# A change to a kernel

A Trainium2 kernel in raw Bass. Each change is traced through the code before it is run; then its result is given, and at the end why.

## The inputs

From the reference program:

~~~python
kernel_name = 'mk_flamingo_gated_d4_seqx_r8_a27d3c'
~~~

The reference program's inputs, by name, type and shape:

~~~text
x: float32 [32, 128, 128]
ctx_1024: float32 [32, 128, 128]
mask_BxSxS2_ff0: float32 [32, 128, 128]
mask_BxS2_ik0: int32 [32, 128]
g_xattn: float32 [4]
g_ffn: float32 [4]
L0_xattn_wq: float32 [128, 128]
L0_xattn_bq: float32 [128]
L0_xattn_wk: float32 [128, 128]
L0_xattn_bk: float32 [128]
L0_xattn_wv: float32 [128, 128]
L0_xattn_bv: float32 [128]
L0_xattn_wo: float32 [128, 128]
L0_xattn_bo: float32 [128]
L0_ffn_w1: float32 [512, 128]
L0_ffn_w2: float32 [128, 512]
L1_ffn_w_gate: float32 [512, 128]
L1_ffn_w_up: float32 [512, 128]
L1_ffn_w_down: float32 [128, 512]
L2_xattn_w_q: float32 [128, 128]
L2_xattn_w_kv: float32 [128, 16]
L2_xattn_w_concat: float32 [128, 128]
L2_ffn_switch_w: float32 [128, 8]
L2_ffn_switch_b: float32 [8]
L2_ffn_w1: float32 [8, 128, 512]
L2_ffn_b1: float32 [8, 512]
L2_ffn_w2: float32 [8, 512, 128]
L2_ffn_b2: float32 [8, 128]
L3_xattn_WQ: float32 [128, 128]
L3_xattn_WK: float32 [128, 128]
L3_xattn_WV: float32 [128, 128]
L3_xattn_WO: float32 [128, 128]
L3_ffn_W_exp: float32 [128, 512]
L3_ffn_b_exp: float32 [512]
L3_ffn_up_weights: float32 [9, 256, 2, 2]
L3_ffn_up_bias: float32 [512]
L3_ffn_down_weights: float32 [9, 256, 2, 2]
L3_ffn_W_con: float32 [512, 128]
L3_ffn_b_con: float32 [128]
L3_ffn_down_bias: float32 [128]
~~~

## The kernel

This version passes the check below. Parts that the changes do not touch are left out, as marked.

~~~python
from contextlib import ExitStack
import concourse.bass as bass
from concourse import mybir
ALU = mybir.AluOpType
ACT = mybir.ActivationFunctionType
AX = mybir.AxisListType
F32 = mybir.dt.float32
BF16 = mybir.dt.bfloat16
F16 = mybir.dt.float16
I32 = mybir.dt.int32
P = 128
NT = 32
NH, DH = 16, 8
NG, HG = 4, 4
NPART = 3
HR = 32
QT = 4
NQ = NT // QT
NP = NT // 2
HID = 512
NC = HID // P
NE = 8
NS = NT + NE
GC = 8
STAGES = 9
EPS = 1e-5
MAGIC = 1.5 * 2.0 ** 23
HALF_ZERO = 1536.0
TO_HALF = MAGIC + 0x6600
QMAX = 127.0
NEG = -1e9
SCORE_SCALE = DH ** -0.5
L1_SCALE = P ** -0.5
LOOP_FROM = 4
LAST_PHASE = "F3"
ORDER = ["L0", "F0", "L1", "F1", "L2", "F2", "L3", "F3"]
def gated_layers(nc, A, out, q_scratch, v_scratch, o_scratch, slot_in, slot_out):
    phases = ORDER[:ORDER.index(LAST_PHASE) + 1]
    ctx = ExitStack()
    with ctx:
        def sb(name, shape, dt=F32):
            return ctx.enter_context(nc.sbuf_tensor(name, shape, dt))
        def sem(name):
            return ctx.enter_context(nc.semaphore(name))
        bank_pair = [ctx.enter_context(nc.psum_tensor(f"bank{2 * i}{2 * i + 1}", [P, 2, 512], F32)) for i in range(4)]
# ... lines 46 to 121 left out
        ctx_one = sb("ctx_one", [P, 2, P])
        xn_quad = sb("xn_quad", [P, QT, P])
        xnT_quad = sb("xnT_quad", [P, QT * P])
        head_of = sb("head_of", [P, NH])
        one_head = sb("one_head", [P, HG])
        max_row = sb("max_row", [P, HG])
        VALS = 2 * QT
        VW = 32
# ... lines 130 to 143 left out
        hidT_bf = hid_bf_space[:, 2 * HID:4 * HID].rearrange("p (b f) -> p b f", b=2)
        xq = o_heads_space[:, :].rearrange("p (n d) -> p n d", d=P)
        xqT_bf = sb("xqT_bf", [P, 2, 2 * P], BF16)
        bit_hid = hid_space.rearrange("p (n f) -> p n f", f=HID)
        bit_gate = q_one[:, 1, 0:2, :].rearrange("p n f -> p (n f)").rearrange("p (n f) -> p n f", f=HID)
        bit_hidT = hid_bf_space[:, 4 * HID:8 * HID].rearrange("p (b f) -> p b f", b=2)
        small = sb("small", [P, 2, 20])
        route_m = sb("route_m", [P, 3, NT])
        expert_no = sb("expert_no", [P, NE])
# ... lines 153 to 163 left out
        def shared_name(name):
            phase, _, signal = name.partition("_")
            if phase in ("F0", "F1"):
                return "bit_" + signal, (phase == "F1" and signal != "hm") * NT
            return name, 0
        def S(name):
            name = shared_name(name)[0]
            if name not in s:
                s[name] = sem(name)
            return s[name]
        def wait(eng, name, value):
            if not isinstance(value, int) or value > 0:
                eng.wait_ge(S(name), value + shared_name(name)[1])
                if not isinstance(value, int) and eng.engine in (nc.sync.engine, nc.gpsimd.engine):
                    eng.sem_inc(S("sp_passed" if eng.engine == nc.sync.engine else "pool_passed"), 1)
        def up_to(value, most):
            return min(value, most) if isinstance(value, int) else value
        def live(u, n=NT):
            return not isinstance(u, int) or 0 <= u < n
        def each_tile(eng, body, lead=1, tail=1, n=NT, loop_from=LOOP_FROM):
            for t in range(-lead, loop_from):
                body(t, t % 2)
            loop_to = n - max(2, 2 * ((lead + 1) // 2))
            with eng.Fori(loop_from, loop_to - 1, 2) as i:
                body(i, 0)
                body(i + 1, 1)
            for t in range(loop_to, n + tail):
                body(t, t % 2)
        def tile_of(buf, t):
            return buf[:, bass.ds(t * P, P)]
        def column(buf, t):
            return buf[:, bass.ds(t, 1)]
        def over_blocks(ap, n):
            return ap.unsqueeze(1).broadcast_to([ap.shape[0], n, ap.shape[1]])
        ATT = {"L0": dict(number=0, gate=0, lag=4), "L2": dict(number=1, gate=2, lag=2),
               "L3": dict(number=2, gate=3, lag=2)}
        STATS_BEFORE = {"L0": 1, "L2": 5, "L3": 7}
        X_LEAD = 10
        def iterations(lag):
            return range(-X_LEAD, NT + lag)
        def quad(t, lead):
            return (t + lead) // QT if (t + lead) % QT == 0 and 0 <= t + lead < NT else None
        def past(eng, name, n):
            if n > 0:
                eng.wait_ge(S(name), n)
        def bit_pairs(layer):
            return NP if layer == "F1" else 0
        def low_halves(ap):
            return ap.bitcast(F16).rearrange("p (f two) -> p two f", two=2)[:, 0, :]
        SET_IDENT, SET_VALS = 5, 9
        block = ctx.enter_context(nc.Block())
        @block.sync
        def _(sp):
# ... lines 217 to 230 left out
            def l0_rows():
                for t in iterations(ATT["L0"]["lag"]):
# ... lines 233 to 245 left out
                    if c is not None:
                        past(sp, "t_xt", c)
                        sp.dma_start(xn_quad[:, :, :].rearrange("i j (h d) -> i (j h) d", d=DH),
                                     q_scratch[QT * c:QT * c + QT].rearrange("u h i d -> i (u h) d")
                                     ).then_inc(S(f"L0_q{c % 2}"), 16)
# ... lines 251 to 272 left out
            sp.dma_start(moe_w2[:, :, :, :].rearrange("p e c d -> p (e c) d"),
                         A["L2_ffn_w2"].rearrange("e (c p) d -> p (e c) d", p=P)).then_inc(S("w_exp"), 16)
            if "F1" in phases:
                sp.wait_ge(S("wq_ready"), 2)
                for i, name in enumerate(("L1_ffn_w_gate", "L1_ffn_w_up")):
# ... lines 278 to 284 left out
            if "F2" in phases:
# ... lines 286 to 299 left out
                each_tile(sp, slots, lead=2, n=NS // 2)
            done = {"L0": "L0_res", "F0": "F0_res", "L1": "L1_res", "F1": "F1_res", "L2": "L2_res",
                    "F2": "B_res", "L3": "L3_res", "F3": "F3_res"}[LAST_PHASE]
            before = 0
            if LAST_PHASE in ("L0", "L2", "L3"):
                done, before = "t_res", NT * ATT[LAST_PHASE]["number"]
            def store(t, p):
                u = t - 1
                if live(u):
                    wait(sp, done, u + 1 + before)
                    sp.dma_start(out[bass.ds(u, 1)].rearrange("u s d -> (u s) d"),
                                 tile_of(x, u)).then_inc(S("stored"), 16)
# ... lines 312 to 314 left out
        def _(pool):
            n_set = 0
            def const(ins):
                nonlocal n_set
                n_set += 1
                ins.then_inc(S("pool_set"), 1)
            def settle():
                pool.wait_ge(S("pool_set"), n_set)
# ... lines 323 to 332 left out
            settle()
            const(pool.memset(vals[:, :, :, DH:DH + 1], 1.0))
            const(pool.memset(nmax_parts[:, :, :], 0.0))
            const(pool.memset(ones_bf[:, :], 1.0))
            settle()
            assert n_set == SET_VALS
            pool.memset(future_add, 0.0).then_inc(S("fut"), 1)
            pool.wait_ge(S("fut"), 1)
            pool.affine_select(out=future_add, in_=future_add, compare_op=ALU.is_ge, fill=NEG,
                               base=0, pattern=[[-1, P]], channel_multiplier=1).then_inc(S("fut"), 1)
            pool.wait_ge(S("fut"), 2)
            pool.tensor_copy(future_bf[:, :], future_add).then_inc(S("fut"), 1)
            pool.memset(zeros[:, :], 0.0).then_inc(S("zero_set"), 1)
            pool.iota(slot_no[:, :], [[1, NS]], base=0, channel_multiplier=0,
                      allow_small_or_imprecise_dtypes=True).then_inc(S("fut"), 1)
            pool.affine_select(out=earlier[:, :], in_=ones[:, :], compare_op=ALU.is_gt, fill=0.0,
                               base=0, pattern=[[1, P]], channel_multiplier=-1).then_inc(S("fut"), 1)
            pool.iota(expert_no[:, :], [[1, NE]], base=0, channel_multiplier=0,
                      allow_small_or_imprecise_dtypes=True).then_inc(S("fut"), 1)
            def keep_ctxT(t, p):
                if live(t + 2):
                    wait(pool, "a_cs", t + 3)
                    pool.tensor_copy(tile_of(contextT, t + 2), oT[:, p, :]).then_inc(S("a_ctxT"), 1)
            each_tile(pool, keep_ctxT, lead=2)
            pool.wait_ge(S("bo"), 1)
            pool.wait_ge(S("a_xn"), NT)
            pool.tensor_tensor(x[:, :].rearrange("p (t d) -> p t d", d=P),
                               x[:, :].rearrange("p (t d) -> p t d", d=P), over_blocks(bo_row[:, :], NT),
                               ALU.add).then_inc(S("x_bo"), 1)
            def butterfly_weights(n):
                src = A["L3_ffn_up_weights"][n] if n < STAGES else A["L3_ffn_down_weights"][2 * STAGES - 1 - n]
                pool.dma_start(bf_w[:, n % 2, :],
                               src.rearrange("k i j -> (k i j)").unsqueeze(0).broadcast_to([P, 1024])
                               ).then_inc(S(f"bf_in{n % 2}"), 16)
            def butterfly(n):
                up = n < STAGES
                k = n if up else 2 * STAGES - 1 - n
                w_n = 2 ** k
                src, dst = n % 2, (n + 1) % 2
                pool.wait_ge(S(f"bf_in{n % 2}"), 16 * (n // 2 + 1))
                wv = bf_w[:, n % 2, :].rearrange("p (n s c) -> p c n s", s=w_n, c=4)
                if up:
                    m = 2
                    def half(buf, i):
                        return buf.rearrange("p m (n two s) -> p two m n s", two=2, s=w_n)[:, i]
                    def tmp(i):
                        return bf_t[:, i, :].rearrange("p (m n s) -> p m n s", m=m, s=w_n)
                    def wgt(c):
                        return wv[:, c].unsqueeze(1).broadcast_to([P, m, HID // 2 // w_n, w_n])
                    a_in, b_in = half(bf_up[:, src], 0), half(bf_up[:, src], 1)
                    a_out, b_out = half(bf_up[:, dst], 0), half(bf_up[:, dst], 1)
                    order = (0, 1, 2, 3)
                else:
                    src, dst = (n - STAGES) % 2, (n - STAGES + 1) % 2
                    def half(buf, i):
                        return buf.rearrange("p (n two s) -> p two n s", two=2, s=w_n)[:, i]
                    def tmp(i):
                        return bf_t[:, i, 0:HID // 2].rearrange("p (n s) -> p n s", s=w_n)
                    def wgt(c):
                        return wv[:, c]
                    a_in, b_in = half(bf_dn[:, src], 0), half(bf_dn[:, src], 1)
                    a_out, b_out = half(bf_dn[:, dst], 0), half(bf_dn[:, dst], 1)
                    order = (0, 2, 1, 3)
                for i, (c, d) in enumerate(zip(order, (a_in, b_in, a_in, b_in))):
                    last = pool.tensor_tensor(tmp(i), d, wgt(c), ALU.mult)
                    last.then_inc(S("bf_step"), 1)
                step = 6 * n + 4
                pool.wait_ge(S("bf_step"), step)
                pool.tensor_tensor(a_out, tmp(0), tmp(1), ALU.add).then_inc(S("bf_step"), 1)
                pool.tensor_tensor(b_out, tmp(2), tmp(3), ALU.add).then_inc(S("bf_step"), 1)
                step = 6 * n + 6
                pool.wait_ge(S("bf_step"), step)
                pool.sem_inc(S("bf_used"), 1)
                if n + 2 < 2 * STAGES:
                    butterfly_weights(n + 2)
            if "F3" in phases:
                pool.wait_ge(S("w_f3"), 16 * 2)
                pool.wait_ge(S("con_T"), 1)
                pool.wait_ge(S("wq_ready"), 5)
                butterfly_weights(0)
                butterfly_weights(1)
            if "F2" in phases:
                pool.wait_ge(S("zeroed"), 16)
                pool.wait_ge(S("R_dest"), 1)
                for t in range(NT):
                    pool.indirect_dma_start(
                        out=slot_in, out_offset=bass.IndirectOffsetOnAxis(ap=dest_int[:, t:t + 1], axis=0),
                        in_=shared[:, t * P:(t + 1) * P], in_offset=None).then_inc(S("scattered"), 16)
                if "F3" in phases:
                    for n in range(STAGES):
                        butterfly(n)
                pool.wait_ge(S("scattered"), 16 * NT)
                pool.wait_ge(S("G_out"), 16 * (NS // 2))
                for t in range(NT):
                    pool.indirect_dma_start(
                        out=shared[:, t * P:(t + 1) * P], out_offset=None, in_=slot_out,
                        in_offset=bass.IndirectOffsetOnAxis(ap=dest_int[:, t:t + 1], axis=0)
                    ).then_inc(S(f"gathered_{t // GC}"), 16)
            if "F3" in phases:
                for n in range(STAGES, 2 * STAGES):
                    butterfly(n)
        @block.scalar
        def _(act):
            def row(name):
                return A[name].unsqueeze(0).broadcast_to([P, A[name].shape[0]])
            act.dma_start(gates[:, 0:4], row("g_xattn")).then_inc(S("gates_in"), 16)
            act.dma_start(gates[:, 4:8], row("g_ffn")).then_inc(S("gates_in"), 16)
            act.dma_start(bq_row[:, :], row("L0_xattn_bq")).then_inc(S("bias_in"), 16)
            act.dma_start(bv_row[:, :], row("L0_xattn_bv")).then_inc(S("bias_in"), 16)
            act.dma_start(bo_row[:, :], row("L0_xattn_bo")).then_inc(S("bias_in"), 16)
            act.dma_start(bk_row[:, :], row("L0_xattn_bk")).then_inc(S("bias_in"), 16)
            act.dma_start(quant_src[:, 0, :].rearrange("p (c d) -> p c d", d=P),
                          A["L0_ffn_w1"].rearrange("(c p) d -> p c d", p=P)).then_inc(S("w_f0"), 16)
            act.dma_start(quant_src[:, 2, :], A["L0_ffn_w2"]).then_inc(S("w_f0"), 16)
            act.dma_start(l2_wq[:, :], A["L2_xattn_w_q"]).then_inc(S("w_att"), 16)
            for i in range(2):
                act.dma_start(l2_wkv[:, i, :].rearrange("p (h d) -> p h d", d=DH),
                              A["L2_xattn_w_kv"][:, i * DH:(i + 1) * DH].unsqueeze(1).broadcast_to([P, NH, DH])
                              ).then_inc(S("w_att"), 16)
            act.dma_start(l2_wo[:, :], A["L2_xattn_w_concat"]).then_inc(S("w_att"), 16)
            act.dma_start(l3_wq[:, :], A["L3_xattn_WQ"]).then_inc(S("w_att"), 16)
            act.dma_start(l3_wkv[:, 0, :], A["L3_xattn_WK"]).then_inc(S("w_att"), 16)
            act.dma_start(l3_wkv[:, 1, :], A["L3_xattn_WV"]).then_inc(S("w_att"), 16)
            act.dma_start(l3_wo[:, :], A["L3_xattn_WO"]).then_inc(S("w_att"), 16)
            act.dma_start(switch_w[:, :], A["L2_ffn_switch_w"]).then_inc(S("w_moe"), 16)
            act.dma_start(switch_b[:, :], row("L2_ffn_switch_b")).then_inc(S("w_moe"), 16)
            act.dma_start(moe_b1n[:, :], A["L2_ffn_b1"].rearrange("e (c p) -> (e c) p", p=P)).then_inc(S("w_moe"), 16)
            act.dma_start(moe_b2_rows[:, :], A["L2_ffn_b2"].rearrange("e d -> (e d)").unsqueeze(0).broadcast_to([P, NE * P])
                          ).then_inc(S("w_moe"), 16)
            act.dma_start(con_nat[:, :, :], A["L3_ffn_W_con"].rearrange("(c p) d -> p c d", p=P)).then_inc(S("w_con"), 16)
            act.dma_start(con_bias[:, 0, :], row("L3_ffn_b_con")).then_inc(S("w_con"), 16)
            act.dma_start(con_bias[:, 1, :], row("L3_ffn_down_bias")).then_inc(S("w_con"), 16)
            act.dma_start(up_row[:, :], A["L3_ffn_up_bias"].unsqueeze(0)).then_inc(S("w_con"), 16)
            act.dma_start(bf_up[:, 0, 0, :], A["L3_ffn_W_exp"]).then_inc(S("w_f3"), 16)
            act.dma_start(bf_up[:, 0, 1, :], row("L3_ffn_b_exp")).then_inc(S("w_f3"), 16)
            act.dma_start(mask_nat[:, :], A["mask_BxS2_ik0"]).then_inc(S("keep_in"), 16)
            act.wait_ge(S("gates_in"), 32)
            act.activation(tgate[:, :], gates[:, :], ACT.Tanh).then_inc(S("tgate"), 1)
            def root(n):
                act.wait_ge(S("var"), n)
                act.activation(var_a[:, :], var_b[:, :], ACT.Sqrt).then_inc(S("std"), 1)
            root(1)
            def l0a(t, p):
                if live(t + 2):
                    wait(act, "a_xt", t + 3)
                    wait(act, "a_qp", t + 1)
                    act.activation(xnT[:, p, :], bank[p][:, 0:P], ACT.Copy).then_inc(S("a_xe"), 1)
            each_tile(act, l0a, lead=2)
            def attention(layer):
                number, own, lag = ATT[layer]["number"], layer != "L0", ATT[layer]["lag"]
                tiles, quads = number * NT, number * NQ
                own_quads = quads - NQ
                if own:
                    act.wait_ge(S("norm"), STATS_BEFORE[layer])
                else:
                    act.wait_ge(S("one_head"), 1)
                def exponentials(u, g):
                    act.wait_ge(S("t_s2"), 2 * (tiles + u) + g + 1)
                    past(act, "t_pv", 2 * (tiles + u - 1) + g + 1)
                    act.activation(probs[:, 2 * g:2 * g + 2, :, :].rearrange("k g i q -> k (g i q)"),
                                   bank_pair[1][:, :, :].rearrange("k g f -> k (g f)"),
                                   ACT.Exp).then_inc(S("t_ex"), 1)
                def one_head_keys(c, i):
                    if i == 0:
                        past(act, "t_s1", 2 * (tiles + QT * (c - 1)))
                        act.wait_ge(S("t_kn"), quads + c + 1)
                    act.activation(k_one[:, c % 2, i, :], k_all[:, c % 2, :], ACT.Copy, scale=one_head[:, i:i + 1]
                                   ).then_inc(S("t_k1"), 1)
                def one_head_queries(c, i):
                    if i == 2:
                        past(act, "t_s2", 2 * (tiles + QT * (c - 1)))
                        act.wait_ge(S("t_qa"), quads + c + 1)
                    act.activation(q_one[:, c % 2, i, :], q_all[:, c % 2, :], ACT.Copy, scale=one_head[:, i:i + 1]
                                   ).then_inc(S("t_q1"), 1)
                for t in iterations(lag):
# ... lines 508 to 537 left out
                    if own and live(u):
                        past(act, "t_xt", quads + u // QT)
                        act.activation(xn_quad[:, u % QT, :], x[:, u * P:(u + 1) * P], ACT.Identity,
                                       bias=shift[:, u:u + 1], scale=rstd[:, u:u + 1]).then_inc(S("t_xn"), 1)
                    c = quad(t, 6)
# ... lines 543 to 558 left out
            attention("L0")
            def bit_ffn(layer, gated):
                pairs = bit_pairs(layer)
                act.wait_ge(S("norm"), 4 if gated else 2)
                for j in range(-5, NP):
                    u = j + 3
                    if live(u, NP):
                        for r in range(2):
                            act.wait_ge(S("bit_hp"), 2 * (pairs + u) + r + 1)
                            if gated:
                                past(act, "bit_hm", 2 * (u - 1) + r + 1)
                                g = act.activation(bit_gate[:, r, :], bank[2 * r], ACT.Silu,
                                                   scale=small[:, u % 2, 12 + r:13 + r])
                            else:
                                past(act, "bit_ht", pairs + u - 1)
                                g = act.activation(bit_hid[:, 2 * (u % 2) + r, :], bank[2 * (u % 2) + r], ACT.Gelu,
                                                   scale=small[:, u % 2, 12 + r:13 + r])
                            g.then_inc(S("bit_ge"), 1)
                    u = j + 5
                    if live(u, NP):
                        past(act, "bit_qx", pairs + u - 1)
                        for n in (2 * u, 2 * u + 1):
                            m = act.activation(xn_quad[:, n % 4, :], tile_of(x, n), ACT.Identity,
                                               bias=shift[:, n:n + 1], scale=rstd[:, n:n + 1])
                        m.then_inc(S("bit_xn"), 1)
                    u = j + 4
                    if live(u, NP):
                        act.wait_ge(S("bit_xt"), pairs + u + 1)
                        past(act, "bit_hp", 2 * (pairs + u - 1))
                        act.activation(xqT_bf[:, u % 2, :], bank[6].bitcast(F16)[:, 0:2 * P], ACT.Copy,
                                       bias=-HALF_ZERO).then_inc(S("bit_xe"), 1)
                    v = j + 2
                    if live(v, NP):
                        act.wait_ge(S("bit_ht"), pairs + v + 1)
                        past(act, "bit_yp", pairs + v - 1)
                        act.activation(bit_hidT[:, v % 2, :], bank[4 + v % 2].bitcast(F16)[:, 0:2 * HID], ACT.Copy,
                                       bias=-HALF_ZERO).then_inc(S("bit_he"), 1)
            if "F0" in phases:
                root(2)
                bit_ffn("F0", False)
            if "L1" in phases:
                root(3)
                def l1(t, p):
# ... lines 602 to 605 left out
                    if live(t + 1):
# ... lines 607 to 609 left out
                        act.activation(hid2[:, 1 - p, 0:P], hid[:, 1 - p, 0:P], ACT.Exp,
                                       bias=small[:, 1 - p, 0:1],
                                       accum_out=small[:, 1 - p, 1:2]).then_inc(S("L1_ex"), 1)
                    if live(t):
                        wait(act, "L1_tp", t + 1)
                        wait(act, "L1_pv", t - 1)
                        act.activation(oT[:, p, :], bank[4 + p][:, 0:P], ACT.Copy).then_inc(S("L1_te"), 1)
                each_tile(act, l1, lead=3)
            if "F1" in phases:
                root(4)
                bit_ffn("F1", True)
            if "L2" in phases:
                root(5)
# ... lines 623 to 625 left out
                def route(t, p):
                    if live(t + 1):
                        wait(act, "R_xt", t + 2)
                        wait(act, "R_lp", t)
                        act.activation(xnT[:, 1 - p, :], bank[1 - p][:, 0:P], ACT.Copy).then_inc(S("R_xe"), 1)
# ... lines 631 to 657 left out
                def f3(t, p):
                    if live(t + 2):
                        wait(act, "F3_xt", t + 3)
                        wait(act, "F3_hp", t + 1)
                        act.activation(xnT[:, p, :], bank[4 + p][:, 0:P], ACT.Copy).then_inc(S("F3_xe"), 1)
                    if live(t + 1):
                        wait(act, "F3_hp", t + 2)
                        wait(act, "F3_yp", t)
                        for c in range(NC):
                            g = act.activation(hid[:, 1 - p, c * P:(c + 1) * P], bank[1 - p][:, c * P:(c + 1) * P],
                                               ACT.Gelu, bias=up_bias[:, c:c + 1])
                        g.then_inc(S("F3_ge"), 1)
                each_tile(act, f3, lead=2)
        @block.tensor
        def _(pe):
# ... lines 673 to 701 left out
            each_tile(pe, l0a, lead=2)
            def attention(layer):
                number, own = ATT[layer]["number"], layer != "L0"
                lag, masked = ATT[layer]["lag"], layer == "L3"
                tiles, quads = number * NT, number * NQ
                own_tiles, own_quads = tiles - NT, quads - NQ
                pe.wait_ge(S("pool_set"), SET_VALS)
                pe.wait_ge(S("fut"), 6)
                if own:
                    pe.wait_ge(S("w_att"), 16 * 8)
                    pe.wait_ge(S("stats"), NT * STATS_BEFORE[layer])
                    if masked:
                        pe.wait_ge(S("keep_diag"), 1)
# ... lines 715 to 717 left out
                wq, wk, wv, wo = {
                    "L0": (None, l0_T[:, 1, :], None, l0_T[:, 3, :]),
                    "L2": (l2_wq[:, :], l2_wkv[:, 0, :], l2_wkv[:, 1, :], l2_wo[:, :]),
                    "L3": (l3_wq[:, :], l3_wkv[:, 0, :], l3_wkv[:, 1, :], l3_wo[:, :])}[layer]
                def group(buf, u, g):
                    at = slice(u % QT * P, u % QT * P + P)
                    rows = slice(HR * g, HR * g + HR)
                    return buf[rows, u // QT % 2, at] if len(buf.shape) == 3 else buf[rows, u // QT % 2, :, at]
# ... lines 726 to 773 left out
                for t in iterations(lag):
# ... lines 775 to 801 left out
                    if c is not None:
# ... lines 803 to 808 left out
                        for j in range(QT):
                            m = pe.transpose(bank[5][:, j * P:(j + 1) * P], xn_quad[:, j, :], ident[:, :])
                        m.then_inc(S("t_xt"), 1)
                    c = quad(t, 5)
# ... lines 813 to 845 left out
            attention("L0")
            def bit_ffn(layer, gated):
                for i in (0, 1, 2):
                    if i == 1 and not gated:
                        continue
                    n = {("F0", 0): 1, ("F0", 2): 2, ("F1", 0): 3, ("F1", 1): 4, ("F1", 2): 5}[layer, i]
                    pe.wait_ge(S("wq_ready"), n)
                    for c in range(NC):
# ... lines 854 to 856 left out
                pe.wait_ge(S("wqT_out"), 2 if not gated else 5)
                pairs = bit_pairs(layer)
                for j in range(-4, NP):
                    u = j + 3
                    if live(u, NP):
                        pe.wait_ge(S("bit_xe"), pairs + u + 1)
                        for r in range(2):
                            xT = xqT_bf[:, u % 2, r * P:(r + 1) * P]
# ... lines 865 to 868 left out
                            else:
                                past(pe, "bit_ge", 2 * (pairs + u - 2) + r + 1)
                                m = pe.matmul(bank[2 * (u % 2) + r], xT, ffn_wT[:, 0, :], start=True, stop=True)
                            m.then_inc(S("bit_hp"), 1)
                    v = j + 1
                    if live(v, NP):
                        pe.wait_ge(S("bit_he"), pairs + v + 1)
                        past(pe, "bit_res", 2 * (pairs + v))
                        for r in range(2):
                            for c in range(NC):
# ... lines 879 to 882 left out
                    u = j + 4
                    if live(u, NP):
                        pe.wait_ge(S("bit_qx"), pairs + u + 1)
                        past(pe, "bit_xe", pairs + u)
                        for r in range(2):
                            m = pe.transpose(bank[6].bitcast(F16)[:, r * P:(r + 1) * P],
                                             low_halves(xq[:, 2 * (u % 2) + r, :]), ident_half[:, :])
                        m.then_inc(S("bit_xt"), 1)
                    v = j + 2
                    if live(v, NP):
                        pe.wait_ge(S("bit_hq"), pairs + v + 1)
                        past(pe, "bit_he", pairs + v - 1)
                        for r in range(2):
                            for c in range(NC):
# ... lines 897 to 900 left out
                        m.then_inc(S("bit_ht"), 1)
            if "F0" in phases:
                pe.wait_ge(S("wsum"), 1)
                pe.matmul(bank[7][:, 0:3], mean_mat[:, :], quant_sum[:, 0:3], start=True,
                          stop=True).then_inc(S("wmean"), 1)
                bit_ffn("F0", False)
            if "L1" in phases:
                def l1(t, p):
# ... lines 909 to 926 left out
                each_tile(pe, l1, lead=3)
            if "F1" in phases:
                pe.wait_ge(S("wsum"), 2)
                pe.matmul(bank[7][:, 0:3], mean_mat[:, :], quant_sum[:, 0:3], start=True,
                          stop=True).then_inc(S("wmean"), 1)
                bit_ffn("F1", True)
            if "L2" in phases:
                attention("L2")
            if "F2" in phases:
                def route(t, p):
                    if live(t + 1):
                        wait(pe, "R_xn", t + 2)
                        wait(pe, "R_xe", t)
                        pe.transpose(bank[1 - p][:, 0:P], xn[:, 1 - p, :], ident[:, :]).then_inc(S("R_xt"), 1)
                    if live(t):
                        wait(pe, "R_xe", t + 1)
                        wait(pe, "R_lg", t - 1)
                        pe.matmul(bank[2 + p][:, 0:NE], xnT[:, p, :], switch_w[:, :], start=True,
                                  stop=True).then_inc(S("R_lp"), 1)
# ... lines 946 to 1021 left out
        def _(dve):
            n_link = 0
            def link(ins):
                nonlocal n_link
                n_link += 1
                ins.then_inc(S("dve_link"), 1)
                dve.wait_ge(S("dve_link"), n_link)
            n_step = 0
            def step(ins):
                nonlocal n_step
                n_step += 1
                ins.then_inc(S("bit_step"), 1)
                return n_step
            def tile_stats(u):
                if isinstance(u, int):
                    dve.bn_stats(stats[:, u, :], x[:, u * P:(u + 1) * P]).then_inc(S("stats"), 1)
                    return
                dve.bn_stats(stats[:, bass.ds(u, 1), :].rearrange("p u s -> p (u s)"), tile_of(x, u)
                             ).then_inc(S("stats"), 1)
            def norm_stats(n, scale_by_keep=False):
# ... lines 1042 to 1048 left out
                link(dve.tensor_scalar(var_b[:, :], var_b[:, :], EPS, None, ALU.add))
                dve.sem_inc(S("var"), 1)
                link(dve.tensor_tensor(mean[:, :], stats[:, :, 1], stats[:, :, 4], ALU.add))
                link(dve.tensor_scalar(mean[:, :], mean[:, :], 0.5, None, ALU.mult))
                dve.wait_ge(S("std"), n)
                link(dve.reciprocal(rstd[:, :], var_a[:, :]))
                if scale_by_keep:
                    link(dve.tensor_tensor(rstd[:, :], rstd[:, :], keep[:, :], ALU.mult))
                link(dve.scalar_tensor_tensor(out=shift[:, :], in0=mean[:, :], scalar=-1.0, in1=rstd[:, :],
                                              op0=ALU.mult, op1=ALU.mult))
                dve.sem_inc(S("norm"), 1)
            def normed(dst, u, name):
                dve.tensor_scalar(dst, tile_of(x, u), column(mean, u), column(rstd, u), ALU.subtract,
                                  ALU.mult).then_inc(S(name), 1)
# ... lines 1063 to 1070 left out
            link(dve.tensor_reduce(max_row[:, :], head_of[:, :].rearrange("p (i g) -> p i g", i=HG), AX.X, ALU.add))
            dve.sem_inc(S("one_head"), 1)
            dve.wait_ge(S("wT"), 1)
            link(dve.tensor_copy(l0_T[:, :, :].rearrange("i n o -> i (n o)"), bank[7][:, :]))
# ... lines 1075 to 1084 left out
            link(dve.tensor_scalar(keep[:, :], bank[5][:, P:P + NT], 0.0, None, ALU.is_equal))
            dve.sem_inc(S("wT_out"), 1)
            dve.wait_ge(S("bias_in"), 64)
            dve.wait_ge(S("tgate"), 1)
# ... lines 1089 to 1107 left out
            each_tile(dve, l0a, lead=3)
            def attention(layer):
                number, own = ATT[layer]["number"], layer != "L0"
                lag, gate = ATT[layer]["lag"], ATT[layer]["gate"]
                tiles, quads = number * NT, number * NQ
                def maxima(u, g):
                    order = 1 - g
                    dve.wait_ge(S("t_s1"), 2 * (tiles + u) + order + 1)
                    dve.tensor_reduce(nmax[:, u % 2, 0, :].rearrange("q (g i) -> q g i", i=HG)[:, 2 * g:2 * g + 2, :],
                                      bank_pair[0][:, :, :].rearrange("q g (i k) -> q g i k", i=HG), AX.X, ALU.max,
                                      negate=True).then_inc(S("t_mx"), 1)
                def one_head_queries(c, i):
                    if i == 0:
                        past(dve, "t_s2", 2 * (tiles + QT * (c - 1)))
                        dve.wait_ge(S("t_qa"), quads + c + 1)
                    dve.tensor_scalar(q_one[:, c % 2, i, :], q_all[:, c % 2, :], one_head[:, i:i + 1], None, ALU.mult
                                      ).then_inc(S("t_q1_dve"), 1)
                def maxima_in_parts(u):
                    done = 4 * (tiles + u)
                    whole, left = nmax[:, u % 2, 0, :], nmax[:, u % 2, 1, :]
                    rows = nmax_parts[:, u % 2, :].rearrange("q (g n i) -> q g n i", g=NG, i=HG)
                    part = [rows[:, :, n, :] for n in range(NPART)]
                    def by_group(ap):
                        return ap.rearrange("q (g i) -> q g i", i=HG)
                    dve.wait_ge(S("t_mx"), 2 * (tiles + u + 1))
                    past(dve, "t_mt", tiles + u - 1)
                    dve.tensor_copy(part[0], by_group(whole)).then_inc(S("t_na"), 1)
                    dve.wait_ge(S("t_na"), done + 1)
                    dve.tensor_tensor(by_group(left), by_group(whole), part[0], ALU.subtract).then_inc(S("t_na"), 1)
                    dve.wait_ge(S("t_na"), done + 2)
                    dve.tensor_copy(part[1], by_group(left)).then_inc(S("t_na"), 1)
                    dve.wait_ge(S("t_na"), done + 3)
                    dve.tensor_tensor(part[2], by_group(left), part[1], ALU.subtract).then_inc(S("t_na"), 1)
                for t in iterations(lag):
# ... lines 1142 to 1174 left out
                    if live(u):
                        sums = bank[6][:, 0:2 * P].rearrange("q (h c) -> q h c", h=NH)
                        dve.wait_ge(S("t_ut"), tiles + u + 1)
                        past(dve, "t_on", tiles + u)
                        link(dve.reciprocal(o_inv[:, :], sums[:, :, DH]))
                        if own:
                            past(dve, "t_ot", tiles + u - 1)
                        elif u >= 2:
                            dve.wait_ge(S(f"L0_oo{u % 2}"), 16 * (u // 2))
                        dve.tensor_tensor(o_tok[:, u % 2, :].rearrange("q (h d) -> q h d", d=DH), sums[:, :, 0:DH],
                                          o_inv[:, :].unsqueeze(2).broadcast_to([P, NH, DH]), ALU.mult
                                          ).then_inc(S("t_on"), 1)
                    if live(t + 2):
                        maxima_in_parts(t + 2)
            attention("L0")
            def quantised_weights(which, n_sum):
                for i in which:
                    link(dve.tensor_reduce(quant_sum[:, i:i + 1], quant_src[:, i, :], AX.X, ALU.add,
                                           apply_absolute_value=True))
                dve.sem_inc(S("wsum"), 1)
                dve.wait_ge(S("wmean"), n_sum)
                link(dve.tensor_scalar(quant_scale[:, :], bank[7][:, 0:3], EPS, None, ALU.max))
                link(dve.reciprocal(quant_inv[:, :], quant_scale[:, :]))
                for i in which:
                    link(dve.tensor_scalar(quant_tmp[:, i, :], quant_src[:, i, :], quant_inv[:, i:i + 1], MAGIC,
                                           ALU.mult, ALU.add))
                    link(dve.tensor_scalar(quant_tmp[:, i, :], quant_tmp[:, i, :], MAGIC, 1.0, ALU.subtract,
                                           ALU.min))
                    dve.tensor_scalar(quant_bf[:, i, :], quant_tmp[:, i, :], -1.0, None,
                                      ALU.max).then_inc(S("wq_ready"), 1)
            def bit_ffn(layer, gated, gate):
                base = 0 if not gated else 2
                for k, i in enumerate((0, 1, 2) if gated else (0, 2)):
                    dve.wait_ge(S("wqT"), base + k + 1)
                    dve.tensor_copy(ffn_wT[:, i, :], bank[i][:, :].bitcast(BF16)[:, 0:HID]).then_inc(S("wqT_out"), 1)
                for col, i in enumerate((0, 0, 2, 2, 1)):
                    if i == 2:
                        link(dve.tensor_scalar(ffn_sw[:, col:col + 1], quant_scale[:, i:i + 1], tgate[:, gate:gate + 1],
                                               None, ALU.mult))
                    else:
                        link(dve.tensor_copy(ffn_sw[:, col:col + 1], quant_scale[:, i:i + 1]))
                pairs = bit_pairs(layer)
                for j in range(-4, NP):
                    u, v = j + 4, j + 2
                    a, b = live(u, NP), live(v, NP)
                    top, whole, inv, scale = (small[:, j % 2, i:i + 4] for i in (0, 4, 8, 12))
                    cols = slice(0 if a else 2, 4 if b else 2)
                    if a:
                        dve.wait_ge(S("bit_xn"), pairs + u + 1)
                        s_top = step(dve.tensor_reduce(top[:, 0:2], xn_quad[:, 2 * (u % 2):2 * (u % 2) + 2, :], AX.X,
                                                       ALU.max, apply_absolute_value=True))
                    if live(j, NP):
                        dve.wait_ge(S("bit_yp"), pairs + j + 1)
                        for r in range(2):
                            dve.scalar_tensor_tensor(out=tile_of(x, 2 * j + r), in0=bank[7][:, r * P:(r + 1) * P],
                                                     scalar=scale[:, 2 + r:3 + r], in1=tile_of(x, 2 * j + r),
                                                     op0=ALU.mult, op1=ALU.add).then_inc(S("bit_res"), 1)
                    if b and gated:
                        past(dve, "bit_ht", pairs + v - 1)
                        for r in range(2):
                            dve.wait_ge(S("bit_ge"), 2 * (pairs + v) + r + 1)
                            dve.scalar_tensor_tensor(out=bit_hid[:, 2 * (v % 2) + r, :], in0=bank[2 * r + 1],
                                                     scalar=small[:, j % 2, 16 + r:17 + r], in1=bit_gate[:, r, :],
                                                     op0=ALU.mult, op1=ALU.mult).then_inc(S("bit_hm"), 1)
                    if b:
                        if gated:
                            dve.wait_ge(S("bit_hm"), 2 * v + 2)
                        else:
                            dve.wait_ge(S("bit_ge"), 2 * (pairs + v) + 2)
                        s_top = step(dve.tensor_reduce(top[:, 2:4], bit_hid[:, 2 * (v % 2):2 * (v % 2) + 2, :], AX.X,
                                                       ALU.max, apply_absolute_value=True))
                    if live(j, NP):
                        dve.wait_ge(S("bit_res"), 2 * (pairs + j) + 1)
                        tile_stats(2 * j)
                    if a or b:
                        dve.wait_ge(S("bit_step"), s_top)
                        s_whole = step(dve.tensor_scalar(whole[:, cols], top[:, cols], EPS, 1.0 / QMAX, ALU.max,
                                                         ALU.mult))
                    if live(j, NP):
                        dve.wait_ge(S("bit_res"), 2 * (pairs + j) + 2)
                        tile_stats(2 * j + 1)
                    if a or b:
                        dve.wait_ge(S("bit_step"), s_whole)
                        s_inv = step(dve.reciprocal(inv[:, cols], whole[:, cols]))
                        dve.tensor_tensor(scale[:, cols], ffn_sw[:, cols], whole[:, cols], ALU.mult)
                        if a and gated:
                            dve.tensor_scalar(small[:, j % 2, 16:18], whole[:, 0:2], ffn_sw[:, 4:5], None, ALU.mult)
                        dve.wait_ge(S("bit_step"), s_inv)
                    if a:
                        past(dve, "bit_xt", pairs + u - 1)
                        for r in range(2):
                            n = 2 * (u % 2) + r
                            m = dve.tensor_scalar(xq[:, n, :], xn_quad[:, n, :], inv[:, r:r + 1], TO_HALF, ALU.mult,
                                                  ALU.add)
                        m.then_inc(S("bit_qx"), 1)
                    if b:
                        for r in range(2):
                            n = 2 * (v % 2) + r
                            m = dve.tensor_scalar(bit_hid[:, n, :], bit_hid[:, n, :], inv[:, 2 + r:3 + r], TO_HALF,
                                                  ALU.mult, ALU.add)
                        m.then_inc(S("bit_hq"), 1)
            if "F0" in phases:
                dve.wait_ge(S("w_f0"), 32)
                link(dve.memset(quant_sum[:, :], 0.0))
                quantised_weights((0, 2), 1)
                norm_stats(2)
                bit_ffn("F0", False, 4)
            if "L1" in phases:
                norm_stats(3)
                def l1(t, p):
                    if live(t + 4):
                        wait(dve, "L1_xt", t + 3)
                        normed(xn[:, p, :], t + 4, "L1_xn")
                    if live(t + 2):
                        wait(dve, "L1_sp", t + 3)
                        wait(dve, "L1_ex", t + 1)
                        dve.scalar_tensor_tensor(out=hid[:, p, 0:P], in0=bank[2 + p][:, 0:P], scalar=L1_SCALE,
                                                 in1=tile_of(add_mask, t + 2), op0=ALU.mult,
                                                 op1=ALU.add).then_inc(S("L1_sm"), 1)
                    if live(t):
                        wait(dve, "L1_ex", t + 1)
                        dve.reciprocal(small[:, p, 2:3], small[:, p, 1:2]).then_inc(S("L1_r"), 1)
                    if live(t + 2):
                        wait(dve, "L1_sm", t + 3)
                        dve.tensor_reduce(small[:, p, 0:1], hid[:, p, 0:P], AX.X, ALU.max,
                                          negate=True).then_inc(S("L1_nm"), 1)
                    if live(t):
                        wait(dve, "L1_r", 2 * t + 1)
                        dve.tensor_scalar(small[:, p, 3:4], small[:, p, 2:3], tgate[:, 1:2], None,
                                          ALU.mult).then_inc(S("L1_r"), 1)
                    if live(t - 1):
                        wait(dve, "L1_r", 2 * t)
                        wait(dve, "L1_pv", t)
                        dve.scalar_tensor_tensor(out=tile_of(x, t - 1), in0=bank[7 - p][:, 0:P],
                                                 scalar=small[:, 1 - p, 3:4], in1=tile_of(x, t - 1), op0=ALU.mult,
                                                 op1=ALU.add).then_inc(S("L1_res"), 1)
                    if live(t - 2):
                        wait(dve, "L1_res", t - 1)
                        tile_stats(t - 2)
                dve.wait_ge(S("mask_in"), 16)
                each_tile(dve, l1, lead=4, tail=2)
            if "F1" in phases:
                dve.wait_ge(S("w_f1"), 48)
                quantised_weights((0, 1, 2), 2)
                norm_stats(4)
                bit_ffn("F1", True, 5)
            if "L2" in phases:
                norm_stats(5)
                attention("L2")
            if "F2" in phases:
                norm_stats(6)
                def route(t, p):
                    if live(t + 2):
                        wait(dve, "R_xt", t + 1)
                        wait(dve, "R_xd", t + 1)
                        normed(xn[:, p, :], t + 2, "R_xn")
                    if live(t + 1):
                        wait(dve, "R_xn", t + 2)
                        dve.tensor_copy(tile_of(shared, t + 1), xn[:, 1 - p, :]).then_inc(S("R_xd"), 1)
                    if live(t):
                        wait(dve, "R_lp", t + 1)
                        dve.tensor_tensor(logits[:, bass.ds(t, 1), :].rearrange("p u e -> p (u e)"),
                                          bank[2 + p][:, 0:NE], switch_b[:, :], ALU.add).then_inc(S("R_lg"), 1)
                each_tile(dve, route, lead=2)
                dve.wait_ge(S("R_lg"), NT)
                def by_tile(i):
                    return route_m[:, i, :].unsqueeze(2).broadcast_to([P, NT, NE])
                def by_expert(ap):
                    return over_blocks(ap, NT)
                link(dve.tensor_reduce(route_m[:, 0, :], logits[:, :, :], AX.X, ALU.max))
                link(dve.tensor_tensor(route_b[:, :, :], logits[:, :, :], by_tile(0), ALU.subtract))
                dve.sem_inc(S("R_sub"), 1)
                dve.wait_ge(S("R_exp"), 1)
                link(dve.tensor_reduce(route_m[:, 1, :], route_a[:, :, :], AX.X, ALU.add))
                link(dve.reciprocal(route_m[:, 2, :], route_m[:, 1, :]))
                link(dve.tensor_scalar(route_a[:, :, :], route_b[:, :, :], 0.0, float(NE), ALU.is_lt, ALU.mult))
                link(dve.tensor_tensor(route_a[:, :, :], route_a[:, :, :], by_expert(expert_no[:, :]), ALU.add))
                link(dve.tensor_reduce(route_m[:, 0, :], route_a[:, :, :], AX.X, ALU.min))
                link(dve.tensor_tensor(route_b[:, :, :], by_expert(expert_no[:, :]), by_tile(0), ALU.is_equal))
                dve.sem_inc(S("R_hot"), 1)
                link(dve.tensor_scalar(gate[:, :], route_m[:, 2, :], tgate[:, 6:7], None, ALU.mult))
                dve.wait_ge(S("R_rank"), 1)
# ... lines 1357 to 1410 left out
                if "L3" in phases:
                    dve.wait_ge(S("G_hp"), NS)
                    dve.wait_ge(S("fut"), 6)
                    link(dve.tensor_tensor(keep_diag, over_blocks(ident[:, :], NT),
                                           keep[:, :].unsqueeze(2).broadcast_to([P, NT, P]), ALU.mult))
                    dve.sem_inc(S("keep_diag"), 1)
                for c in range(NT // GC):
                    dve.wait_ge(S(f"gathered_{c}"), 16 * GC)
# ... lines 1419 to 1428 left out
            if "F3" in phases:
                norm_stats(8)
                dve.wait_ge(S("bf_used"), 2 * STAGES)
                link(dve.tensor_tensor(up_row[:, :], up_row[:, :], bf_up[0:1, STAGES % 2, 1, :], ALU.add))
                dve.sem_inc(S("up_row"), 1)
                dve.wait_ge(S("wT"), 6)
                link(dve.tensor_copy(w_down[:, :, :].rearrange("p c d -> p (c d)"), bank[0]))
                link(dve.tensor_copy(up_bias[:, :], bank[1][:, 0:NC]))
                dve.sem_inc(S("f3_bias"), 1)
                link(dve.tensor_tensor(con_bias[:, 0, :], con_bias[:, 0, :], con_bias[:, 1, :], ALU.add))
                link(dve.tensor_scalar(con_bias[:, 0, :], con_bias[:, 0, :], tgate[:, 7:8], None, ALU.mult))
                def f3(t, p):
                    if live(t + 3):
                        wait(dve, "F3_xt", t + 2)
                        normed(xn[:, 1 - p, :], t + 3, "F3_xn")
                    if live(t):
                        dve.tensor_tensor(tile_of(x, t), tile_of(x, t), con_bias[:, 0, :],
                                          ALU.add).then_inc(S("F3_b"), 1)
                        wait(dve, "F3_b", t + 1)
                        wait(dve, "F3_yp", t + 1)
                        dve.scalar_tensor_tensor(out=tile_of(x, t), in0=bank[2 + p][:, 0:P],
                                                 scalar=tgate[:, 7:8], in1=tile_of(x, t), op0=ALU.mult,
                                                 op1=ALU.add).then_inc(S("F3_res"), 1)
                each_tile(dve, f3, lead=3)
def kernel(**inputs):
# ... lines 1454 to 1459 left out
    for name, a in inputs.items():
        a = _np.ascontiguousarray(a)
        arrays[f"in_{name}_dram"] = a
        args[name] = nc.dram_tensor(f"in_{name}_dram", a.shape, _mybir.dt.from_np(a.dtype), kind="ExternalInput").ap()
    out = nc.dram_tensor("out_0_dram", (NT, P, P), F32, kind="ExternalOutput").ap()
    slots = [nc.dram_tensor(f"slot_{n}", (NS * P, P), F32).ap() for n in ("in", "out")]
    scratch = [nc.dram_tensor(f"{n}_scratch", (NT, NH, P, DH), F32).ap() for n in "qvo"]
# ... lines 1467 to 1470 left out
~~~

## The check

Each version is built for the chip and then run in the instruction-level simulator with its race detector on. The run must end, and the outputs must be finite and agree with the reference within bounds. A version can fail by a data race, a semaphore race, a deadlock, NaN or inf, wrong values, a read of memory that it has not written, or a refusal by the build. The simulator fills memory that was never written with NaN and refuses most reads of bytes that still belong to an earlier tile. The race detector takes semaphore waits and drains, with what follows from them, as order. Queue order serves between TensorE's matmuls and transposes, except in the row-tile case below; on another engine it does not order a compute instruction's write after an earlier compute instruction's read, whatever the distance. It also counts as data races, when nothing orders them, two engines on one PSUM bank and 32-partition quadrant, reads included; two matmuls from different row tiles of one tiling mode into one bank and quadrant; and two Pool instructions in which different Q7 cores both read or both write the same 16 partitions, the cores being counted from each operand's start partition. A wait on an engine's compute instruction covers its earlier compute instructions. Most reads of SBUF or PSUM bytes last written under another tensor's name are refused, padding included.

## Change 1, to the kernel above

~~~diff
--- before.py
+++ after.py
@@ -405,6 +405,18 @@
                 pool.sem_inc(S("bf_used"), 1)
                 if n + 2 < 2 * STAGES:
                     butterfly_weights(n + 2)
+            def quantised_tokens(layer):
+                pairs = bit_pairs(layer)
+                for u in range(NP):
+                    pool.wait_ge(S("bit_inv"), pairs + u + 1)
+                    past(pool, "bit_xt", pairs + u - 1)
+                    for r in range(2):
+                        n = 2 * (u % 2) + r
+                        m = pool.tensor_scalar(xq[:, n, :], xn_quad[:, n, :], small[:, u % 2, 8 + r:9 + r], TO_HALF,
+                                               ALU.mult, ALU.add)
+                    m.then_inc(S("bit_qx"), 1)
+            quantised_tokens("F0")
+            quantised_tokens("F1")
             if "F3" in phases:
                 pool.wait_ge(S("w_f3"), 16 * 2)
                 pool.wait_ge(S("con_T"), 1)
@@ -1255,18 +1267,15 @@
                         tile_stats(2 * j + 1)
                     if a or b:
                         dve.wait_ge(S("bit_step"), s_whole)
-                        s_inv = step(dve.reciprocal(inv[:, cols], whole[:, cols]))
+                        if a:
+                            past(dve, "bit_qx", pairs + u - 1)
                         dve.tensor_tensor(scale[:, cols], ffn_sw[:, cols], whole[:, cols], ALU.mult)
                         if a and gated:
                             dve.tensor_scalar(small[:, j % 2, 16:18], whole[:, 0:2], ffn_sw[:, 4:5], None, ALU.mult)
+                        s_inv = step(dve.reciprocal(inv[:, cols], whole[:, cols]))
                         dve.wait_ge(S("bit_step"), s_inv)
-                    if a:
-                        past(dve, "bit_xt", pairs + u - 1)
-                        for r in range(2):
-                            n = 2 * (u % 2) + r
-                            m = dve.tensor_scalar(xq[:, n, :], xn_quad[:, n, :], inv[:, r:r + 1], TO_HALF, ALU.mult,
-                                                  ALU.add)
-                        m.then_inc(S("bit_qx"), 1)
+                        if a:
+                            dve.sem_inc(S("bit_inv"), 1)
                     if b:
                         for r in range(2):
                             n = 2 * (v % 2) + r
~~~

### Trace

1. The hunks in order.
   - Hunk 1 adds `quantised_tokens(layer)` on Pool and calls it for F0 and F1, ahead of `pool.wait_ge(S("w_f3"), 32)`. It reads `xn_quad` and `small[:, u % 2, 8:10]`, writes `xq`, waits on `bit_inv` and `bit_xt`, and increments `bit_qx`.
   - Hunk 2, in the DVE loop of `bit_ffn`, moves the reciprocal into `inv` behind the writes of `scale` and `small[..., 16:18]`, and puts `past(dve, "bit_qx", pairs + u - 1)` before them.
   - It also removes the DVE `xq` instructions with their `bit_xt` wait, and adds `dve.sem_inc(S("bit_inv"), 1)`.

2. Indices. DVE has `u = j + 4`, so `u % 2 == j % 2`. `inv` is `small[:, j % 2, 8:12]`, and its columns 0:2 are columns 8 and 9, which is what Pool reads as `8 + r`. `n = 2 * (u % 2) + r` gives slots 0,1 for even u and 2,3 for odd u. ACT writes `xn_quad[:, n % 4, :]` with n = 2u, 2u+1, the same slots. PE reads `xq[:, 2 * (u % 2) + r, :]`. All agree.

3. Counts of `bit_inv`. The increment is under `if a`, nested in `if a or b`, for j = -4..11, so 16 per layer. Pool waits for 1..16 in F0 and 17..32 in F1, with `bit_pairs` giving 0 and 16. `shared_name("bit_inv")` has phase "bit", so the name stays and no offset is added. Only DVE increments it. `bit_qx` is now incremented by Pool alone, 16 per layer, so no wait can be met by increments from two engines.

4. Does `bit_inv` prove that its data has landed? `sem_inc` is a sequencer operation and by itself is no completion signal. The line before it is `dve.wait_ge(S("bit_step"), s_inv)`, and `s_inv` rides on the reciprocal itself. That wait also covers the earlier DVE instructions: the reduction of `xn_quad`, the write of `scale`, and in F1 the write of columns 16:18. This matters for ACT, which reads `small[:, u % 2, 12 + r]` after `bit_hp`. The chain is scale, reciprocal, `bit_inv`, Pool's `bit_qx`, PE's `bit_xt`, ACT's `bit_xe`, PE's `bit_hp`, ACT. With the reciprocal placed first as before, `scale` would have been outside that chain; the new order includes it.

5. Pool reads `xn_quad`. The writer is ACT, through `bit_xn`. DVE waited `bit_xn >= pairs + u + 1` before its reduction, and Pool learns it through `bit_inv`. For the next overwrite, ACT has `past(act, "bit_qx", pairs + u - 1)`. At u = 2 in F0 that is 1, meaning Pool finished u = 0. At u = 9 it is 8, so u = 7 is finished, the last user of slots 2,3. The DVE reduction of u-2 is also behind that count, through `bit_inv`.
   The `bit_qx` increment is on r = 1 only. A wait on an engine's compute instruction covers its earlier compute instructions, and each Q7 core finishes its share of r = 0 before its share of r = 1, so r = 0 is covered.

6. Pool writes `xq` slot u % 2 after PE read it for u-2. `past(pool, "bit_xt", pairs + u - 1)`: u = 2 waits 1, u = 15 waits 14. F1 u = 0 waits 15, which is F0's u = 14, and u = 1 waits 16, F0's u = 15. Each is the last reader of that slot. The same wait orders Pool's write after its own write two trips earlier.

7. `xq` is a view of `o_heads_space`, which other phases may use in left-out lines. Can Pool write it before an L0 or L1 user is done? The first Pool write in F0 needs `bit_inv >= 1`, which DVE gives at the point where it formerly wrote `xq`, after waiting for its own earlier work. So Pool inherits what DVE knew there. A later user ordered after PE's reads is also ordered after Pool's writes, because PE waited on `bit_qx`.

8. DVE overwrites `inv` columns 0:2 while Pool might still read them. `past(dve, "bit_qx", pairs + u - 1)` stands before the reciprocal. F0 u = 2 waits 1, u = 15 waits 14; F1 u = 0 waits 15 and u = 1 waits 16. Each covers Pool's read of u-2 in that slot. At j = 12..15, `a` is false, no wait is made, and `cols` is `slice(2, 4)`, so only columns 10:12 are written. DVE's writes to `top` (0:4), `whole` (4:8), `scale` (12:16) and 16:18 are disjoint from 8:10. L1's printed writes to `small` use columns 0:4.

9. Removed block: DVE no longer waits `bit_xt >= pairs + u - 1`. What did that wait protect?
   - The `xq` write has moved along with its wait.
   - The `scale` 0:2 overwrite at j follows ACT's read for u-2 = j+2 = v. F0 waits `bit_ge` to `2 * (pairs + v) + 2` in `if b`; F1 waits it per r before `bit_hm`.
   - `bit_hid` in F1 still has `past(dve, "bit_ht", pairs + v - 1)`; in F0, ACT itself waits `bit_ht` before writing.
   - The residual into `x` still follows `bit_yp`, and ACT's read of those tiles precedes `bit_xn`.
   - The in-place pass over `bit_hid` is ordered by `bit_step` after the reduction.

   Nothing printed depended on it alone.

10. Neighbours on DVE. `scale` and columns 16:18 read `whole` after `wait_ge(bit_step, s_whole)`. Columns 16:18 were read at the same j by the gated product, and `bit_hm >= 2 * v + 2` closes that read before the overwrite. `inv[:, 2 + r]` is read after the `s_inv` wait. Its overwrite two trips later comes behind several `bit_step` waits on later instructions.

11. Deadlock. DVE at j waits for Pool's u-2 = j+2. That needs `bit_inv` from DVE's iteration j-2 and PE's `xt` of u = j. The former code had DVE wait for `xt` of u = j+2, a stronger demand. Pool's u waits on PE's u-2; PE's `xt(u)` needs ACT's `xe(u-1)`, which needs `xt(u-1)` and `hp(u-2)`. Each points backward. First trips: j = -4 and -3 make no `bit_qx` wait in F0, Pool does u = 0 and 1, PE transposes, ACT copies.

12. Pool's place in its queue. The loop comes after `keep_ctxT` and `x_bo`, which L0 needs, and before the butterfly weights and the scatter, which F2 and F3 need. Could L1, F1 or an earlier phase wait on what is now behind it? The printed waits on `bf_in`, `bf_used`, `scattered` and `gathered` are in F2, F3 or on Pool itself. `con_T` and `wq_ready >= 5` are waited for later than before, which cannot block. Pool between F0 and F1 simply waits for `bit_inv` 17 while L1 runs.

13. Legality. All operands are fp32 in SBUF, starting at partition 0, over 128 partitions; none is in PSUM, which GpSimd cannot reach. The cores' shares therefore match between instructions, and no two cores touch the same 16 partitions. The scalar is a [P, 1] column with one fp32 immediate. `TO_HALF` is 12582912 + 26112, exact in fp32. The rounding trick needs multiply, then add in fp32. The Trainium skill's "GPSIMD Engine Reference" says that the ordinary elementwise path there computes in fp32; it does not describe rounding between the two operations of `tensor_scalar`, a small leftover risk. One semaphore is added.

14. After F1, attention L2 has ACT write `xn_quad` again. ACT waited `bit_xt >= 32` at its last trip, and that follows from `bit_qx` 32, so Pool's last read is done.

15. Weighing: no fault was found. The riskiest new access is Pool's read of `small[:, u % 2, 8:10]` against DVE's reciprocal two trips later, closed by `past(dve, "bit_qx", pairs + u - 1)`. Close behind is the `scale` ordering for ACT, closed by the reciprocal's new place before `wait_ge(S("bit_step"), s_inv)`. The forecast is a pass.

Verdict before the run: it passes the check (chance of passing: 88 in 100).

### Result

The version passed the check. It also gave the right result on a Trainium2 chip.

## Why change 1 passed

A near version failed with a data race:

~~~text
RaceCondition: Single-core race (core 0)
READ(small) without proper synchronization with prior op WRITE(small) which is DVE instruction #618, but this READ is only synchronized with DVE instructions through #617.
Prior Instruction I-14702 : DVE Reciprocal wait:S[bit_step]>=2 out=[dt.float32@small_set+8:[[40, 128], [1, 2]]] in=[dt.float32@small_set+4:[[40, 128], [1, 2]]]  update:S[bit_step]++1
[cut]
~~~

From that version to this one:

~~~diff
--- before.py
+++ after.py
@@ -1268,12 +1268,13 @@
                     if a or b:
                         dve.wait_ge(S("bit_step"), s_whole)
-                        past(dve, "bit_qx", pairs + u - 2)
-                        s_inv = step(dve.reciprocal(inv[:, cols], whole[:, cols]))
                         if a:
-                            dve.sem_inc(S("bit_inv"), 1)
+                            past(dve, "bit_qx", pairs + u - 1)
                         dve.tensor_tensor(scale[:, cols], ffn_sw[:, cols], whole[:, cols], ALU.mult)
                         if a and gated:
                             dve.tensor_scalar(small[:, j % 2, 16:18], whole[:, 0:2], ffn_sw[:, 4:5], None, ALU.mult)
+                        s_inv = step(dve.reciprocal(inv[:, cols], whole[:, cols]))
                         dve.wait_ge(S("bit_step"), s_inv)
+                        if a:
+                            dve.sem_inc(S("bit_inv"), 1)
                     if b:
                         for r in range(2):
~~~

The easiest place to break is the handoff of `inv` from DVE to Pool. Pool's only notice is `dve.sem_inc(S("bit_inv"), 1)`. The PSUM page of the Trainium skill says that the sequencer waits only for dispatch, not completion, so such an increment is no completion signal. Here `dve.wait_ge(S("bit_step"), s_inv)` stands before it, and `s_inv` is attached to the reciprocal.

The near version incremented `bit_inv` straight after `step(dve.reciprocal(...))`, with that wait only later. Its message fits: the prior write is `DVE Reciprocal` with `wait:S[bit_step]>=2`, DVE instruction #618, writing `small_set+8` over two columns, while the reader is ordered only through #617. That is the first trip (reduction 1, `whole` 2, reciprocal 3). The reader is not named; likely it is Pool's `tensor_scalar` with scalar `small[:, u % 2, 8 + r:9 + r]`.

The old code had DVE itself read `inv` after the same wait, so no handoff existed. Putting the reciprocal last also lets `s_inv` cover `scale` and columns 16:18. Reuse is kept by `past(dve, "bit_qx", pairs + u - 1)`, which covers Pool's read of u-2. The near version's `- 2` covers only u-3; a failure from that alone was not run.

The trace in hindsight. The forecast was right. Step 4 decided it: it separated the bare `sem_inc` from the awaited reciprocal, and step 8 closed the reuse of columns 8 and 9. One detail is false, and it does not change the verdict. Step 8 gives `cols` as `slice(2, 4)` for j = 12..15, but `b` is live only to j = 13; at j = 14 and 15 `cols` is `slice(2, 2)` and nothing is written. Recounted: 16 increments of `bit_inv` per layer (j = -4 to 11), F1 waits of 15 and 16 for u = 0 and 1, and 0x6600 = 26112. Step 7 rested partly on left-out users of `o_heads_space`, and step 13 left open the rounding between multiply and add on Pool. The simulator pass settles the first for the checker; the right result on the chip answers the second for this run.

To carry over. When work moves to another engine behind a bare `sem_inc`, check that the issuing engine first waits on a semaphore attached to the last producing instruction or to a later compute instruction of its own, or makes an explicit drain. Check too that the count guarding reuse reaches the reader that last used that slot.
